# A change to a kernel

A Trainium2 kernel in raw Bass. Each change is traced through the code before it is run; then its result is given, and at the end why.

## The inputs

From the reference program:

~~~python
kernel_name = 'mk_sandwich_d1_jaxref_r8_205f3d'
~~~

The reference program's inputs, by name, type and shape:

~~~text
L0_attn_x: float32 [2, 1024, 128]
L0_attn_Wq: float32 [128, 128]
L0_attn_Wk: float32 [128, 128]
L0_attn_Wv: float32 [128, 256]
L0_attn_Wg: float32 [128, 256]
L0_attn_Wgk1: float32 [128, 16]
L0_attn_Wgk2: float32 [16, 128]
L0_attn_bgk2: float32 [128]
L0_attn_Wo: float32 [256, 128]
L0_attn_rms_w: float32 [64]
L0_ffn_wqkv: float32 [2, 128, 1536]
L0_ffn_q_scale: float32 [2, 64]
L0_ffn_k_scale: float32 [2, 64]
L0_ffn_wo: float32 [2, 512, 128]
L0_ffn_ln_g: float32 [2, 128]
L0_ffn_ln_b: float32 [2, 128]
L0_ffn_w1: float32 [2, 128, 682]
L0_ffn_b1: float32 [2, 682]
L0_ffn_w2: float32 [2, 341, 128]
L0_ffn_b2: float32 [2, 128]
~~~

## The kernel

This version passes the check below. Parts that the changes do not touch are left out, as marked.

~~~python
from contextlib import ExitStack
import concourse.bass as bass
from concourse import mybir
F32 = mybir.dt.float32
BF16 = mybir.dt.bfloat16
U32 = mybir.dt.uint32
ALU = mybir.AluOpType
ACT = mybir.ActivationFunctionType
AX = mybir.AxisListType
P = 128
EPS = 1e-5
LN2 = 0.6931471805599453
def wait(engine, semaphore, count):
    if isinstance(count, int) and count <= 0:
        return
    engine.wait_ge(semaphore, count)
def build_program(nc, x, Wq, Wk, Wv, Wg, Wgk1, Wgk2, bgk2, Wo, rms_w,
# ... lines 18 to 21 left out
    NT = B * TILES_PER_BATCH
# ... lines 23 to 27 left out
    DEPTH, _, QKV = wqkv.shape
# ... lines 29 to 33 left out
    HID = w2.shape[1]
    NJ = (HID + P - 1) // P
    ROWS = [min(P, HID - j * P) for j in range(NJ)]
    GROUP = 4
    assert B == 2 and D == P and 2 * CH == P and 2 * W == P
    ctx = ExitStack()
    with ctx:
        def sb(name, cols, dt=F32):
            return ctx.enter_context(nc.sbuf_tensor(name, [P, cols], dt))
# ... lines 43 to 58 left out
        scales = sb("scales", DEPTH * 2 * DH)
        wqk_sb = sb("wqk_sb", 2 * P)
        wvg_sb = sb("wvg_sb", 2 * GV)
# ... lines 62 to 70 stand in the diff
        wqkv_sb = sb("wqkv_sb", DEPTH * QKV)
        wo_sb = sb("wo_sb", DEPTH * PAIRS * D)
        w1_sb = sb("w1_sb", DEPTH * 2 * HID)
        w2_sb = sb("w2_sb", DEPTH * NJ * D)
        def b1_col(l, half, j):
            at = B1_AT + (l * 2 + half) * NJ + j
# ... lines 77 to 80 left out
        stream = [(ping, pong)[l % 2] for l in range(DEPTH + 1)]
# ... lines 82 to 85 left out
        hid = sb("hid", 2 * NJ * GROUP * P)
# ... lines 87 to 147 left out
        mv_z = sb("mv_z", 2)
        ln_z = sb("ln_z", 1)
        rstd_z = sb("rstd_z", 1)
        zn = sb("zn", 2 * P)
        gelu = sb("gelu", 2 * GROUP * P)
        st_o = sb("st_o", NT * 6)
        mv_o = sb("mv_o", NT * 2)
        ln_o = sb("ln_o", NT)
        rstd_o = sb("rstd_o", NT)
        shift_o = sb("shift_o", NT)
        ON_ACT = 6
        xo, res = x_in, stream[DEPTH - 1]
        d = sems("d_ident d_const d_masks d_x0 d_x1 d_low d_qk d_vg d_out_w d_gcols d_qkv d_cols d_scales d_tab d_ffn d_half d_out")
        s = sems(
# ... lines 162 to 166 left out
            "osq_ready oss_ready oln_ready or_ready og1_ready og2_ready ogt_done ogt_ready y_done y_stats y_aggr "
            "y_ln y_rstd yn_ready x1_ready f_stats f_aggr f_ln f_rstd xf_ready "
# ... lines 169 to 175 stand in the diff
            at = (n % B) * (T + 1) + (n // B) * P
            return h_t[:, at:at + P]
# ... lines 178 to 185 left out
        def iterate(engine, step, first=-2, end=NT + 2, before={}):
            for k in range(first, end):
                if k in before:
                    before[k]()
                step(k, k % 2)
        def staged(fn, k, parity, lag, *args):
            n = k + lag
            if isinstance(n, int) and not 0 <= n < NT:
                return
            fn(n, (parity + lag) % 2, *args)
# ... lines 196 to 202 stand in the diff
            return min(count, most) if isinstance(count, int) else count
        @block.sync
        def _(sp):
# ... lines 206 to 226 left out
            for l in range(DEPTH):
# ... lines 228 to 232 left out
            sp.dma_start(wqkv_sb[:, :].rearrange("p (l n) -> p l n", l=DEPTH),
                         wqkv.rearrange("l k n -> k l n")).then_inc(d["d_qkv"], 16)
            sp.dma_start(wo_sb[:, :].rearrange("p (l c n) -> p l c n", l=DEPTH, c=PAIRS),
                         wo.rearrange("l (c p) n -> p l c n", p=P)).then_inc(d["d_qkv"], 16)
            sp.dma_start(w1_sb[:, :].rearrange("p (l n) -> p l n", l=DEPTH),
                         w1.rearrange("l k n -> k l n")).then_inc(d["d_ffn"], 16)
            w2v = w2_sb[:, :].rearrange("p (l c n) -> p l c n", l=DEPTH, c=NJ)
            for l in range(DEPTH):
                sp.dma_start(w2v[:, l, 0:NJ - 1, :],
                             w2[l, 0:(NJ - 1) * P, :].rearrange("(c p) n -> p c n", p=P)).then_inc(d["d_ffn"], 16)
                sp.dma_start(w2v[0:ROWS[-1], l, NJ - 1, :], w2[l, (NJ - 1) * P:HID, :]).then_inc(d["d_ffn"], 16)
                sp.dma_start(w2v[ROWS[-1]:ROWS[-1] + 1, l, NJ - 1, :], b2[l:l + 1, :]).then_inc(d["d_ffn"], 16)
            for l in range(DEPTH):
                for n in range(NT):
                    N = NT * l + n
                    at = (n % 4) * D
                    sp.wait_ge(s["mid_ready"], N + 1)
                    wait(sp, s["zn_ready"], N - 3)
# ... lines 251 to 257 left out
            for g in range(NG - 1):
                sp.wait_ge(s["res_ready"], g + 1)
                for b in range(B):
                    t0 = g * GROUP // B
                    sp.dma_start(out[b, t0 * P:(t0 + GROUP // B) * P, :].rearrange("(t p) d -> p t d", p=P),
                                 ov[:, g * GROUP + b:(g + 1) * GROUP:B, :]).then_inc(d["d_out"], 16)
# ... lines 264 to 268 left out
            sp.wait_ge(d["d_out"], 16 * (B * (NG - 1) + 2))
        @block.gpsimd
        def _(pool):
# ... lines 272 to 277 left out
            with nc.allow_non_contiguous_dma(reason="per-partition columns of the small vectors"):
                pool.dma_start(columns[:, 4:4 + DEPTH], ln_g.rearrange("l p -> p l")).then_inc(d["d_cols"], 16)
                pool.dma_start(columns[:, 4 + DEPTH:4 + 2 * DEPTH],
                               ln_b.rearrange("l p -> p l")).then_inc(d["d_cols"], 16)
                for l in range(DEPTH):
                    for half in range(2):
                        at = B1_AT + (l * 2 + half) * NJ
                        pool.dma_start(columns[:, at:at + NJ - 1],
                                       b1[l, half * HID:half * HID + (NJ - 1) * P].rearrange("(j p) -> p j", p=P)
                                       ).then_inc(d["d_cols"], 16)
                        pool.dma_start(columns[0:ROWS[-1], at + NJ - 1:at + NJ],
                                       b1[l, half * HID + (NJ - 1) * P:(half + 1) * HID].rearrange("(p a) -> p a", a=1)
                                       ).then_inc(d["d_cols"], 16)
            pool.wait_ge(s["zero_pool"], 1)
            def cos_table(l):
                sc_b = scales[:, l * 2 * DH:(l + 1) * 2 * DH].unsqueeze(1).to_broadcast([P, TILES_PER_BATCH, 2 * DH])
                pool.tensor_tensor(cos_t[:, :].rearrange("p (t c) -> p t c", c=2 * DH),
                                   cos_base[:, :].rearrange("p (t c) -> p t c", c=2 * DH), sc_b, ALU.mult
                                   ).then_inc(s["cos_ready"], 1)
            def sin_table(l):
                sc_b = scales[:, l * 2 * DH:(l + 1) * 2 * DH].unsqueeze(1).to_broadcast([P, TILES_PER_BATCH, 2 * DH])
                pool.tensor_tensor(sin_t[:, :].rearrange("p (t c) -> p t c", c=2 * DH),
                                   sin_base[:, :].rearrange("p (t c) -> p t c", c=2 * DH), sc_b, ALU.mult
                                   ).then_inc(s["table_ready"], 1)
            def first_cos_table():
                pool.wait_ge(d["d_tab"], 2 * 16)
                pool.wait_ge(d["d_scales"], 2 * DEPTH * 16)
                cos_table(0)
            def gate_o(n, par):
# ... lines 307 to 309 left out
                pool.tensor_tensor(og2[:, par * GV:(par + 1) * GV], og1[:, :], silu[:, par * GV:(par + 1) * GV],
                                   ALU.mult).then_inc(s["og2_ready"], 1)
            def add_y(n, par):
                wait(pool, s["yn_ready"], n + 1)
                pool.tensor_tensor(tile_of(x_attn, n), tile_of(x_in, n), yn[:, :], ALU.add).then_inc(s["x1_ready"], 1)
# ... lines 315 to 317 left out
            iterate(pool, gla_step, before={2: first_cos_table, 3: lambda: sin_table(0)})
            pool.wait_ge(s["go_done"], NT)
            pool.wait_ge(s["x1_ready"], NT)
            for slot in range(2):
                at = (slot * NJ + NJ - 1) * GROUP * P
                ins = pool.memset(hid[ROWS[-1] // 32 * 32:P, at:at + GROUP * P], 1.0)
            ins.then_inc(s["ones_ready"], 1)
            pool.wait_ge(s["ones_ready"], 1)
            for l in range(DEPTH):
                base = NT * l
                def rotate_add(n, par):
                    N = base + n
                    wait(pool, s["rot_ready"], N + 1)
                    wait(pool, s["qkt_done"], N - 1)
                    wait(pool, s["vup_ready"], base + max(n - 1, 0))
                    a, b, o = (t.rearrange("p (h e r) -> p h e r", e=2, r=DH // 2) for t in
                               (rot1[:, :], rot2[:, :], qr[:, par * 2 * INNER:(par + 1) * 2 * INNER]))
                    pool.tensor_tensor(o, a, b[:, :, ::-1, :], ALU.add).then_inc(s["add_ready"], 1)
                def scale_qk(n, par):
# ... lines 337 to 339 left out
                    wait(pool, s["vup_ready"], base + max(n - 1, 0))
                    a = qr[:, par * 2 * INNER:(par + 1) * 2 * INNER].rearrange("p (h e) -> p h e", e=DH)
                    pool.tensor_tensor(a, a, inv[:, :].unsqueeze(2).to_broadcast([P, 2 * AH, DH]), ALU.mult
                                       ).then_inc(s["qr_ready"], 1)
                def mix_values(n, par):
# ... lines 345 to 348 left out
                    pool.tensor_scalar(v_mix[0:W, (n % 4) * W_:(n % 4 + 1) * W_], v_cur[0:W, par * W_:(par + 1) * W_],
                                       1.0, 0.0, ALU.mult, ALU.add).then_inc(s["vlow_ready"], 1)
                def keep_values(n, par):
# ... lines 352 to 357 left out
                    pool.tensor_scalar(v_mix[W:P, at:at + W_], v_cur[W:P, par * W_:(par + 1) * W_], 1.0, 0.0, ALU.mult, ALU.add
                                       ).then_inc(s["vup_ready"], 1)
                def step(k, par):
                    staged(scale_qk, k, par, 1)
# ... lines 362 to 373 stand in the diff
                pool.wait_ge(s["xo_ready"], min(2 * (g + 1), ON_ACT // 2))
                wait(pool, s["xo_act_ready"], (g + 1) * GROUP - ON_ACT)
                pool.tensor_tensor(res[:, c], xo[:, c], x_attn[:, c], ALU.add).then_inc(s["res_ready"], 1)
        @block.tensor
        def _(pe):
# ... lines 379 to 459 left out
            def transpose_o(n, par):
                wait(pe, s["og2_ready"], n + 1)
                wait(pe, s["ogt_ready"], n)
                for c in range(2):
                    ins = pe.transpose(b_og[:, c * P:(c + 1) * P],
                                       og2[:, par * GV + c * P:par * GV + (c + 1) * P], ident)
                ins.then_inc(s["ogt_done"], 1)
# ... lines 467 to 488 left out
            pe.wait_ge(d["d_ident"], 16)
            iterate(pe, gla_step)
# ... lines 491 to 497 stand in the diff
                    ins = mm(bank[block_banks(b)[half]][0:ROWS[j], :], w1_sb[:, at:at + ROWS[j]],
                             z_t[:, g * FB:(g + 1) * FB])
                ins.then_inc(s["h1_done"], 1)
            def hidden_products(m, g, half):
# ... lines 502 to 508 stand in the diff
                    o = bank[product_bank(g, half)][:, i * P:(i + 1) * P]
                    for j in range(NJ):
                        K = P if j < NJ - 1 else ROWS[j] + 1
                        at = ((G % 2) * NJ + j) * FB + i * P
# ... lines 513 to 528 stand in the diff
            pe.wait_ge(s["zero_pool"], 1)
            for l in range(DEPTH):
                base = NT * l
                wl = wqkv_sb[:, l * QKV:(l + 1) * QKV]
                def free_bank(n, gla, ffn, left=0):
                    if isinstance(n, int) and n == 0:
                        for name in gla if l == 0 else ():
                            pe.wait_ge(s[name], NT)
                        if l:
                            a_layer = {"hid_ready": NG * NJ, "ffn_ready": 2 * NG}[ffn]
                            pe.wait_ge(s[ffn], a_layer * l - left)
                def transpose_in(n, par):
                    N = base + n
                    free_bank(n, ("xnt_ready", "low_ready", "kabs_ready", "gmin_ready"), "hid_ready", NG * NJ - 4)
# ... lines 543 to 548 stand in the diff
                    wait(pe, s["z_ready"], N - 6)
                    pe.transpose(p_mix[:, 0:P], tile_of(stream[l], n), ident).then_inc(s["xtr_done"], 1)
                def project_qk(n, par):
                    N = base + n
                    wait(pe, s["ht_ready"], N + 1)
# ... lines 554 to 560 stand in the diff
                    N = base + n
                    free_bank(n, ("atm_ready",), "ffn_ready")
                    wait(pe, s["ht_ready"], N + 1)
                    wait(pe, s["vcur_ready"], N)
                    wait(pe, s["ot_ready"], N - 1)
                    mm(p_vo[:, :], h_cols(n), wl[:, 2 * INNER:3 * INNER]).then_inc(s["v_done"], 1)
                def transpose_qk(n, par):
                    N = base + n
                    free_bank(n, ("s1_ready", "s2_ready", "og1_ready"), "hid_ready")
                    wait(pe, s["qr_ready"], N + 1)
                    wait(pe, s["on_ready"], N - 1)
# ... lines 572 to 575 left out
                def scores(n, par):
# ... lines 577 to 581 left out
                    wait(pe, s["pt0_ready"], N)
                    wait(pe, s["pt1_ready"], N)
# ... lines 584 to 614 left out
                def weigh_values(n, par):
                    N = base + n
                    wait(pe, s["qkt_ready"], capped(N + 2, base + NT))
                    wait(pe, s["vcur_ready"], N + 1)
                    wait(pe, s["vlow_ready"], N + 1)
                    wait(pe, s["vup_ready"], base + max(n - 1, 0))
                    for a in range(2):
                        wait(pe, s[("pt0_ready", "pt1_ready")[a]], N + 1)
# ... lines 623 to 629 left out
                def transpose_o(n, par):
                    N = base + n
                    wait(pe, s["on_ready"], N + 1)
                    wait(pe, s["vcur_ready"], capped(N + 2, base + NT))
                    wait(pe, s["ot_ready"], N)
                    for c in range(PAIRS):
                        ins = pe.transpose(p_vo[:, c * P:(c + 1) * P], o_n[:, c * P:(c + 1) * P], ident)
                    ins.then_inc(s["ot_done"], 1)
                def project_o(n, par):
# ... lines 639 to 645 stand in the diff
                                 start=(c == 0), stop=(c == PAIRS - 1))
                    ins.then_inc(s["wo_done"], 1)
# ... lines 648 to 654 stand in the diff
                def attn_step(k, par):
                    staged(scores, k, par, 0)
# ... lines 657 to 660 left out
                    staged(project_o, k, par, -1)
                    staged(transpose_probs, k, par, 0)
# ... lines 663 to 693 stand in the diff
            b_xg, b_qk, b_vg, b_at, b_kv, b_o, b_og, b_y = bank
            def ln_of_x(n, par):
# ... lines 696 to 799 left out
            def gla_step(k, par):
# ... lines 801 to 821 left out
                staged(decay_of_q, k, par, 1)
                staged(gate_sigmoid, k, par, 0)
# ... lines 824 to 841 stand in the diff
                base = NT * l
                def copy_h_t(n, par):
                    N = base + n
                    at = (n % B) * (T + 1) + (n // B) * P
                    wait(act, s["xtr_done"], N + 1)
                    if n == 0:
                        wait(act, s["v_done"], base)
                        wait(act, s["qk_done"], base)
                    act.activation(h_t[0:D // 2, at:at + P], p_mix[0:D // 2, 0:P], ACT.Copy)
                    act.activation(h_t[D // 2:P, at + 1:at + 1 + P], p_mix[D // 2:P, 0:P], ACT.Copy
                                   ).then_inc(s["ht_ready"], 1)
                def squares(n, par):
                    N = base + n
                    wait(act, s["rot_ready"], N + 1)
                    wait(act, s["ss_ready"], N)
                    act.activation(sq[:, :], p_qk[:, :], ACT.Square).then_inc(s["sq_ready"], 1)
# ... lines 858 to 878 left out
                def copy_probs_t(n, par):
                    N = base + n
                    wait(act, s["pv_done"], N)
                    for a in range(2):
                        wait(act, s[("pt0_done", "pt1_done")[a]], N + 1)
                        act.activation(probs_t[:, a * 512:(a + 1) * 512], p_sc[:, a * 512:(a + 1) * 512], ACT.Copy
                                       ).then_inc(s[("pt0_ready", "pt1_ready")[a]], 1)
                def copy_o_t(n, par):
                    N = base + n
                    wait(act, s["ot_done"], N + 1)
                    wait(act, s["wo_done"], N)
                    act.activation(o_t[:, :], p_vo[:, :], ACT.Copy).then_inc(s["ot_ready"], 1)
                def copy_v_cur(n, par):
# ... lines 892 to 895 left out
                    wait(act, s["vup_ready"], N - 1)
# ... lines 897 to 899 left out
                def ln_of_z(n, par):
                    N = base + n
                    wait(act, s["z_aggr"], N + 1)
                    act.activation(ln_z[:, :], mv_z[:, 1:2], ACT.Ln, bias=eps_col).then_inc(s["z_ln"], 1)
                def rstd_of_z(n, par):
                    N = base + n
                    wait(act, s["z_ln"], N + 1)
                    wait(act, s["zn_ready"], N)
                    act.activation(rstd_z[:, :], ln_z[:, :], ACT.Exp, scale=-0.5).then_inc(s["z_rstd"], 1)
                def copy_z_t(n, par):
                    N = base + n
                    wait(act, s["zt_done"], N + 1)
                    act.activation(z_t[:, bass.ds(n * P, P)], p_mix[:, 3 * P:4 * P], ACT.Identity,
                                   bias=lnb_col[l], scale=lng_col[l]).then_inc(s["z_ready"], 1)
                def attn_step(k, par):
                    staged(ln_of_squares, k, par, 1)
                    staged(inverse_norms, k, par, 1)
                    staged(copy_o_t, k, par, -1)
                    if k + 3 > 1:
                        staged(copy_h_t, k, par, 3)
# ... lines 920 to 922 left out
                    staged(rstd_of_z, k, par, -2)
                    staged(copy_qk_t, k, par, 1)
                    staged(copy_probs_t, k, par, 0)
# ... lines 926 to 939 stand in the diff
                act.activation(ln_o[:, n0:n1], mv_o[:, 2 * n0 + 1:2 * n1:2], ACT.Ln, bias=eps_col
                               ).then_inc(s["lno_ready"], 1)
                act.wait_ge(s["lno_ready"], i + 1)
                act.activation(rstd_o[:, n0:n1], ln_o[:, n0:n1], ACT.Exp, scale=-0.5).then_inc(s["rstdo_ready"], 1)
                if i == 0:
                    act.wait_ge(s["shifto_ready"], 1)
                    for n in range(ON_ACT, NT - GROUP):
                        act.activation(tile_of(xo, n), tile_of(stream[DEPTH], n), ACT.Identity,
                                       bias=shift_o[:, n:n + 1], scale=rstd_o[:, n:n + 1]
                                       ).then_inc(s["xo_act_ready"], 1)
        @block.vector
# ... lines 951 to 956 stand in the diff
            for buf in (kg_tok, a_t):
                ins = dve.memset(buf[:, :], 0.0)
# ... lines 959 to 970 left out
            def normalise_x(n, par):
                wait(dve, s["x_rstd"], n + 1)
                wait(dve, s["xt_done"], n - 1)
                dve.tensor_scalar(xn[:, par * P:(par + 1) * P], tile_of(x_in, n), mv_x[:, 2 * par:2 * par + 1],
                                  rstd_x[:, par:par + 1], ALU.subtract, ALU.mult).then_inc(s["xn_ready"], 1)
# ... lines 976 to 981 left out
            def gate_silu(n, par):
                wait(dve, s["gsig_ready"], n + 1)
                wait(dve, s["og2_ready"], n - 1)
                dve.tensor_tensor(silu[:, par * GV:(par + 1) * GV], b_vg[:, GV:2 * GV], g_sig[:, :], ALU.mult
                                  ).then_inc(s["silu_ready"], 1)
            def decay_min(n, par):
# ... lines 988 to 992 left out
                dve.tensor_scalar(gk_min[:, :], b_xg[:, P:2 * P], bgk2_col, 0.0, ALU.add, ALU.min
# ... lines 994 to 1000 left out
            def decay_cumulate(n, par):
# ... lines 1002 to 1006 left out
                dve.tensor_tensor_scan(cum[:, :], keep, logsig[:, :], 0.0, ALU.mult, ALU.add
                                       ).then_inc(s["cum_ready"], 1)
            def decay_last(n, par):
                wait(dve, s["cum_ready"], n + 1)
                wait(dve, s["decg_ready"], n)
                dve.tensor_scalar(last16[:, :], cum[:, CH - 1:P:CH], GATE, None, ALU.mult).then_inc(s["last_ready"], 1)
            def decay_q(n, par):
# ... lines 1014 to 1017 left out
                for h in range(GH):
                    r = slice(h * GDK, (h + 1) * GDK)
                    ins = dve.scalar_tensor_tensor(out=qg[r, (par * GH + h) * P:(par * GH + h + 1) * P],
                                                   in0=b_qk[r, 0:P], scalar=float(GDK) ** -0.5, in1=dec_q[r, :],
                                                   op0=ALU.mult, op1=ALU.mult)
                ins.then_inc(s["qg_ready"], 1)
            def decay_k(n, par):
# ... lines 1025 to 1027 left out
                dve.tensor_tensor(kd[:, par * P:(par + 1) * P], b_qk[:, P:2 * P], dec_k[:, :], ALU.mult
                                  ).then_inc(s["kd_ready"], 1)
            def decay_kg(n, par):
# ... lines 1031 to 1033 left out
                dve.tensor_tensor(kg[:, :], b_qk[:, P:2 * P], dec_g[:, :], ALU.mult).then_inc(s["kg_ready"], 1)
# ... lines 1035 to 1041 left out
            def state_1(n, par):
# ... lines 1043 to 1047 left out
                dve.scalar_tensor_tensor(out=st[:, GDV:2 * GDV], in0=st[:, 0:GDV], scalar=dlast[:, 2 * par:2 * par + 1],
                                         in1=b_kv[:, P:P + GDV], op0=ALU.mult, op1=ALU.add).then_inc(s["s1_ready"], 1)
            def state_2(n, par):
# ... lines 1051 to 1053 left out
                dve.scalar_tensor_tensor(out=st[:, 0:GDV], in0=st[:, GDV:2 * GDV],
                                         scalar=dlast[:, 2 * par + 1:2 * par + 2],
                                         in1=b_kv[:, P + GDV:P + 2 * GDV], op0=ALU.mult, op1=ALU.add
                                         ).then_inc(s["s2_ready"], 1)
            def sum_o(n, par):
                wait(dve, s["osq_ready"], n + 1)
                wait(dve, s["oln_ready"], n)
                dve.tensor_reduce(o_ss[:, :], o_sq[:, :].rearrange("p (h v) -> p h v", h=GH), AX.X, ALU.add
                                  ).then_inc(s["oss_ready"], 1)
            def scale_o(n, par):
                wait(dve, s["or_ready"], n + 1)
                wait(dve, s["og2_ready"], n)
                dve.tensor_tensor(og1[:, :].rearrange("p (h v) -> p h v", h=GH),
                                  b_o[:, 0:GV].rearrange("p (h v) -> p h v", h=GH),
                                  o_r[:, :].unsqueeze(2).to_broadcast([P, GH, GDV]), ALU.mult).then_inc(s["og1_ready"], 1)
# ... lines 1069 to 1074 left out
            def normalise_y(n, par):
                wait(dve, s["y_rstd"], n + 1)
                wait(dve, s["x1_ready"], n)
                dve.tensor_scalar(yn[:, :], b_y[:, 0:D], mv_y[:, 0:1], rstd_y[:, :], ALU.subtract, ALU.mult
# ... lines 1079 to 1085 left out
            def normalise_f(n, par):
                wait(dve, s["f_rstd"], n + 1)
                dve.tensor_scalar(tile_of(stream[0], n), tile_of(x_attn, n), mv_f[:, 0:1], rstd_f[:, :],
                                  ALU.subtract, ALU.mult).then_inc(s["xf_ready"], 1)
# ... lines 1090 to 1113 left out
            iterate(dve, gla_step, end=NT + 1)
            def add_ffn(m, g, half):
                G = m * NG + g
                n0 = g * GROUP + 2 * half
                dve.wait_ge(s["h2_done"], 2 * G + half + 1)
                dve.tensor_tensor(stream[m + 1][:, n0 * D:(n0 + 2) * D],
                                  bank[product_bank(g, half)][:, half * 2 * D:(half + 1) * 2 * D],
                                  middle[:, (n0 + 2) * D:(n0 + 4) * D], ALU.add).then_inc(s["ffn_ready"], 1)
                if m == DEPTH - 1:
                    dve.wait_ge(s["ffn_ready"], 2 * G + half + 1)
                    for n in (n0, n0 + 1):
                        dve.bn_stats(st_o[:, 6 * n:6 * n + 6], tile_of(stream[m + 1], n)).then_inc(s["sto_ready"], 1)
                    for n in (n0, n0 + 1):
                        dve.wait_ge(s["sto_ready"], n + 1)
                        dve.bn_aggr(mv_o[:, 2 * n:2 * n + 2], st_o[:, 6 * n:6 * n + 6]).then_inc(s["mvo_ready"], 1)
            def normalise_out(n):
                dve.wait_ge(s["rstdo_ready"], 1 if n < NT - GROUP else 2 + (n - (NT - GROUP)) // 2)
                for m in (n, n + 1):
# ... lines 1132 to 1140 stand in the diff
                            dve.wait_ge(s["ones_ready"], 1)
                        if j == 0:
                            wait(dve, s["h2_done"], 2 * (m * NG + g - 1))
                        at = (((m * NG + g) % 2) * NJ + j) * FB
                        dve.scalar_tensor_tensor(out=hid[0:ROWS[j], at:at + FB],
                                                 in0=bank[block_banks(g * NJ + j)[0]][0:ROWS[j], :], scalar=b1_col(m, 0, j),
                                                 in1=gelu[0:ROWS[j], (i % 2) * FB:(i % 2 + 1) * FB],
# ... lines 1148 to 1168 stand in the diff
            dve.tensor_copy(masks_bf[:, :], consts[:, 3 * P:6 * P]).then_inc(s["cast_consts"], 1)
            dve.wait_ge(s["zero_pool"], 1)
            for l in range(DEPTH):
                base = NT * l
                def rotate(n, par):
                    N = base + n
                    if n == 0:
                        dve.wait_ge(s["table_ready"], l + 1)
                    wait(dve, s["qk_done"], N + 1)
                    wait(dve, s["add_ready"], N)
                    x = p_qk[:, :].rearrange("p (i h e) -> p i h e", i=2, e=DH)
                    for table, o in ((cos_t, rot1), (sin_t, rot2)):
                        tab = table[:, (n // B) * 2 * DH:(n // B + 1) * 2 * DH].rearrange("p (i e) -> p i e", i=2)
                        ins = dve.tensor_tensor(o[:, :].rearrange("p (i h e) -> p i h e", i=2, e=DH), x,
                                                tab.unsqueeze(2).to_broadcast([P, 2, AH, DH]), ALU.mult)
                    ins.then_inc(s["rot_ready"], 1)
                def sum_squares(n, par):
                    N = base + n
                    wait(dve, s["sq_ready"], N + 1)
                    wait(dve, s["ssc_ready"], N)
                    dve.tensor_reduce(ss[:, :], sq[:, :].rearrange("p (h e) -> p h e", e=DH), AX.X, ALU.add
                                      ).then_inc(s["ss_ready"], 1)
                def bound_squares(n, par):
                    N = base + n
                    wait(dve, s["ss_ready"], N + 1)
                    wait(dve, s["ssl_ready"], N)
                    dve.tensor_scalar(ssc[:, :], ss[:, :], 1e-24, None, ALU.max).then_inc(s["ssc_ready"], 1)
# ... lines 1196 to 1203 left out
                def subtract_max(n, par, a):
# ... lines 1205 to 1207 left out
                    dve.tensor_tensor(heads_of(probs, a, par * AH * P), heads_of(p_sc, a),
                                      neg_max[:, a * PAIRS:(a + 1) * PAIRS].unsqueeze(2).to_broadcast([P, PAIRS, P]), ALU.add
# ... lines 1210 to 1213 left out
                def row_reciprocals(n, par):
                    N = base + n
                    wait(dve, s["pv_done"], N + 1)
                    wait(dve, s["on_ready"], N)
                    dve.reciprocal(row_rec[:, :].rearrange("p (a c e) -> p a c e", a=2, e=1), weighed(DH, 1)
                                   ).then_inc(s["rec_ready"], 1)
                def normalise_o(n, par):
                    N = base + n
                    wait(dve, s["rec_ready"], N + 1)
                    wait(dve, s["ot_done"], N)
                    dve.tensor_tensor(o_n[:, :].rearrange("p (c a e) -> p a c e", a=2, e=DH), weighed(0, DH),
                                      row_rec[:, :].rearrange("p (a c) -> p a c", a=2).unsqueeze(3)
                                      .to_broadcast([P, 2, PAIRS, DH]), ALU.mult).then_inc(s["on_ready"], 1)
                def add_attention(n, par):
                    N = base + n
                    wait(dve, s["wo_done"], N + 1)
                    dve.tensor_tensor(middle[:, bass.ds((n + 2) * D, D)], p_mix[:, P:2 * P], tile_of(stream[l], n),
                                      ALU.add).then_inc(s["mid_ready"], 1)
                def stats_z(n, par):
                    N = base + n
                    wait(dve, d["d_half"], 48 * (N + 1))
                    wait(dve, s["z_aggr"], N)
                    dve.bn_stats(st_z[:, :], hcat[:, n % 4 * P:(n % 4 + 1) * P]).then_inc(s["z_stats"], 1)
                def aggregate_z(n, par):
                    N = base + n
                    wait(dve, s["z_stats"], N + 1)
                    wait(dve, s["zn_ready"], N)
                    dve.bn_aggr(mv_z[:, :], st_z[:, :]).then_inc(s["z_aggr"], 1)
                def normalise_z(n, par):
                    N = base + n
                    wait(dve, s["z_rstd"], N + 1)
                    wait(dve, s["zt_done"], N - 1)
                    dve.tensor_scalar(zn[:, par * P:(par + 1) * P], hcat[:, n % 4 * P:(n % 4 + 1) * P], mv_z[:, 0:1],
                                      rstd_z[:, :], ALU.subtract, ALU.mult).then_inc(s["zn_ready"], 1)
                def attn_step(k, par):
                    staged(row_reciprocals, k, par, -1)
                    staged(normalise_o, k, par, -1)
# ... lines 1251 to 1254 left out
                    staged(stats_z, k, par, -2)
                    staged(aggregate_z, k, par, -2)
                    staged(rotate, k, par, 2)
                    staged(normalise_z, k, par, -2)
# ... lines 1259 to 1273 stand in the diff
                c = slice(n * D, (n + 2) * D)
                dve.tensor_tensor(res[:, c], xo[:, c], x_attn[:, c], ALU.add).then_inc(s["last_res_ready"], 1)
# ... lines 1276 to 1290 left out
def rotary_tables(n, dh, window, qk_scale):
    import numpy as np
    half = np.arange(0, dh, 2, dtype=np.float32)
    freq = (np.float32(1.0) / np.power(np.float32(10000.0), half / np.float32(dh))).astype(np.float32)
# ... lines 1295 to 1297 left out
    base = ((half + np.float32(0.4 * dh)) / np.float32(1.4 * dh)).astype(np.float64)
# ... lines 1299 to 1304 left out
        both = np.stack([g * sc * qk_scale, g / sc], axis=1)
# ... lines 1306 to 1326 left out
~~~

## The check

Each version is built for the chip and then run in the instruction-level simulator with its race detector on. The run must end, and the outputs must be finite and agree with the reference within bounds. A version can fail by a data race, a semaphore race, a deadlock, NaN or inf, wrong values, a read of memory that it has not written, or a refusal by the build. The simulator fills memory that was never written with NaN and refuses most reads of bytes that still belong to an earlier tile.

## Change 1, to the kernel above

~~~diff
--- before.py
+++ after.py
@@ -62,9 +62,11 @@
         wgk1_sb = sb("wgk1_sb", RANK)
         wgk2_sb = sb("wgk2_sb", P)
         wout_sb = sb("wout_sb", 2 * D)
+        rstd_half = sb("rstd_half", 1)
         columns = sb("columns", 4 + 2 * DEPTH + DEPTH * 2 * NJ)
         bgk2_col, rms_col = columns[:, 0:1], columns[:, 1:2]
         eps_col, norm_bias_col = columns[:, 2:3], columns[:, 3:4]
+        half_power = rstd_half[:, :]
         lng_col = [columns[:, 4 + l:5 + l] for l in range(DEPTH)]
         lnb_col = [columns[:, 4 + DEPTH + l:5 + DEPTH + l] for l in range(DEPTH)]
         B1_AT = 4 + 2 * DEPTH
@@ -169,7 +171,7 @@
             "table_ready cos_ready xtr_done ht_ready qk_done rot_ready sq_ready ss_ready ssc_ready ssl_ready inv_ready "
             "add_ready qr_ready qkt_done qkt_ready v_done vcur_ready vlow_ready vup_ready sc_done max_ready sub_ready "
             "p_ready pt0_done pt1_done pt0_ready pt1_ready pv_done rec_ready on_ready ot_done ot_ready wo_done mid_ready "
-            "z_stats z_aggr z_ln z_rstd zn_ready zt_done z_ready "
+            "z_stats z_aggr z_ln z_rstd half_ready zn_ready zt_done z_ready "
             "ones_ready h1_done gelu_ready hid_ready h2_done ffn_ready sto_ready mvo_ready "
             "lno_ready rstdo_ready shifto_ready xo_ready xo_act_ready res_ready last_res_ready")
         def h_cols(n):
@@ -196,7 +198,7 @@
         NG, FB = NT // GROUP, GROUP * P
         LAST = NT - 1
         def block_banks(i):
-            return ((1, 2), (6, 7), (4, 5), (0, 3))[i] if i < 4 else ((6, 7), (4, 5))[i % 2]
+            return ((1, 2), (6, 7), (4, 5), (1, 2))[i] if i < 4 else ((6, 7), (4, 5))[i % 2]
         def product_bank(g, half):
             return 7 if (g, half) == (NG - 1, 1) else 3
         def capped(count, most):
@@ -362,12 +364,21 @@
                     staged(mix_values, k, par, 0)
                     staged(keep_values, k, par, 0)
                     staged(rotate_add, k, par, 2)
+                def rstd_of_z(n):
+                    N = base + n
+                    wait(pool, s["z_ln"], N + 1)
+                    wait(pool, s["zn_ready"], N)
+                    pool.tensor_tensor(rstd_z[:, :], ln_z[:, :], half_power, ALU.pow).then_inc(s["z_rstd"], 1)
                 iterate(pool, step, first=-2, end=NT)
                 if l + 1 < DEPTH:
                     pool.wait_ge(s["rot_ready"], base + NT)
                     pool.wait_ge(s["vup_ready"], base + NT)
                     cos_table(l + 1)
                     sin_table(l + 1)
+                pool.wait_ge(s["half_ready"], 1)
+                pool.wait_ge(s["vup_ready"], base + NT)
+                for n in (NT - 2, NT - 1):
+                    rstd_of_z(n)
             pool.wait_ge(s["vup_ready"], DEPTH * NT)
             for g in range(NT // GROUP - 1):
                 c = slice(g * GROUP * D, (g + 1) * GROUP * D)
@@ -491,7 +502,9 @@
             def hidden_block(m, g, j):
                 i = (m * NG + g) * NJ + j
                 b = g * NJ + j
-                if b > 3:
+                if j == 0:
+                    pe.wait_ge(s["z_ready"], NT * m + (g + 1) * GROUP)
+                if b >= 3:
                     pe.wait_ge(s["hid_ready"], i - 1 if b > 5 else i - 2)
                 for half in (1, 0):
                     at = m * 2 * HID + half * HID + j * P
@@ -502,7 +515,7 @@
                 G = m * NG + g
                 pe.wait_ge(s["hid_ready"], (G + 1) * NJ)
                 if (g, half) == (0, 0):
-                    pe.wait_ge(s["hid_ready"], (G + 1) * NJ + 1)
+                    pe.wait_ge(s["ot_ready"], NT * (m + 1))
                 elif product_bank(g, half) == product_bank(0, 0):
                     wait(pe, s["ffn_ready"], 2 * G + half)
                 for i in (2 * half, 2 * half + 1):
@@ -513,16 +526,15 @@
                         ins = mm(o, hid[0:K, at:at + P], w2_sb[0:K, (m * NJ + j) * D:(m * NJ + j + 1) * D],
                                  start=(j == 0), stop=(j == NJ - 1))
                 ins.then_inc(s["h2_done"], 1)
-            def feed_forward(m, *first_tile):
-                pe.wait_ge(s["z_ready"], NT * (m + 1))
-                for g in range(NG):
+            def feed_forward(m, groups, beside):
+                for g in groups:
                     for j in range(NJ):
-                        if g == NG - 2 and j > 0 and first_tile:
-                            first_tile[j - 1]()
-                        if g > 0:
-                            hidden_block(m, g, j)
+                        for fn in beside.get((g, j), ()):
+                            fn()
+                        hidden_block(m, g, j)
                         if g > 0 and j > 0:
                             hidden_products(m, g - 1, j - 1)
+            def last_products(m):
                 hidden_products(m, NG - 1, 0)
                 hidden_products(m, NG - 1, 1)
             pe.wait_ge(d["d_qkv"], 32)
@@ -543,6 +555,8 @@
                     if l == 0:
                         pe.wait_ge(s["xf_ready"], n + 1)
                     elif n in (0, 2, GROUP):
+                        if n == 0:
+                            pe.wait_ge(s["z_ready"], base)
                         pe.wait_ge(s["ffn_ready"], 2 * NG * (l - 1) + {0: 1, 2: 2, GROUP: 2 * NG}[n])
                     wait(pe, s["ht_ready"], N)
                     wait(pe, s["mid_ready"], N - 4)
@@ -554,7 +568,7 @@
                     wait(pe, s["sq_ready"], N)
                     wait(pe, s["rot_ready"], N)
                     free_bank(n, ("qg_ready", "kd_ready", "kg_ready", "v_ready", "silu_ready"), "hid_ready",
-                              NG * NJ - 1)
+                              NG * NJ - 4)
                     mm(p_qk[:, 0:INNER], h_cols(n), wl[:, 0:INNER])
                     mm(p_qk[:, INNER:2 * INNER], h_cols(n), wl[:, INNER:2 * INNER]).then_inc(s["qk_done"], 1)
                 def project_v(n, par):
@@ -639,7 +653,7 @@
                     N = base + n
                     wait(pe, s["ot_ready"], N + 1)
                     wait(pe, s["ht_ready"], capped(N + 5, base + NT))
-                    wait(pe, s["z_ready"], N - 2)
+                    wait(pe, s["z_ready"], N - 2 if n < NT - 1 else N - 1)
                     wait(pe, s["mid_ready"], N)
                     for c in range(PAIRS):
                         ins = mm(p_mix[:, P:2 * P], o_t[:, c * P:(c + 1) * P], wo_sb[:, (l * PAIRS + c) * D:(l * PAIRS + c + 1) * D],
@@ -648,7 +662,7 @@
                 def transpose_z(n, par):
                     N = base + n
                     wait(pe, s["zn_ready"], N + 1)
-                    wait(pe, s["mid_ready"], capped(N + 3, base + NT))
+                    wait(pe, s["mid_ready"], base + min(n + 3 if n < NT - 3 else n + 2, NT))
                     wait(pe, s["ht_ready"], capped(N + 7, base + NT))
                     wait(pe, s["z_ready"], N)
                     pe.transpose(p_mix[:, 3 * P:4 * P], zn[:, par * P:(par + 1) * P], ident).then_inc(s["zt_done"], 1)
@@ -663,31 +677,39 @@
                     staged(project_v, k, par, 1)
                     staged(transpose_z, k, par, -3)
                     staged(weigh_values, k, par, 0)
-                def early_blocks():
-                    if l == 0:
-                        pe.wait_ge(d["d_ffn"], 16 * 7)
-                    pe.wait_ge(s["z_ready"], base + GROUP)
-                    pe.wait_ge(s["rot_ready"], base + NT)
-                    pe.wait_ge(s["sq_ready"], base + NT)
-                    hidden_block(l, 0, 0)
-                    pe.wait_ge(s["pt0_ready"], base + NT)
-                    pe.wait_ge(s["pt1_ready"], base + NT)
-                    hidden_block(l, 0, 1)
-                def last_early_block():
-                    pe.wait_ge(s["on_ready"], base + NT)
-                    hidden_block(l, 0, 2)
+                def drain():
+                    last = NT - 1
+                    def first_block():
+                        transpose_z(last - 2, (last - 2) % 2)
+                        if l == 0:
+                            pe.wait_ge(d["d_ffn"], 16 * 7)
+                        pe.wait_ge(s["rot_ready"], base + NT)
+                        pe.wait_ge(s["sq_ready"], base + NT)
+                    def second_block():
+                        transpose_o(last, last % 2)
+                        pe.wait_ge(s["pt0_ready"], base + NT)
+                        pe.wait_ge(s["pt1_ready"], base + NT)
+                    def third_block():
+                        project_o(last, last % 2)
+                        pe.wait_ge(s["on_ready"], base + NT)
+                    feed_forward(l, (0, 1), {(0, 0): (first_block,), (0, 1): (second_block,), (0, 2): (third_block,),
+                                             (1, 0): (lambda: transpose_z(last - 1, (last - 1) % 2),),
+                                             (1, 2): (lambda: transpose_z(last, last % 2),)})
                 def enter():
                     transpose_in(0, 0)
                 def enter_on():
                     project_qk(0, 0)
                     transpose_in(1, 1)
                 if l:
-                    feed_forward(l - 1, enter, enter_on)
+                    feed_forward(l - 1, range(2, NG), {(NG - 2, 1): (enter,), (NG - 2, 2): (enter_on,)})
+                    last_products(l - 1)
                 else:
                     enter()
                     enter_on()
-                iterate(pe, attn_step, first=-1, end=NT + 3, before={NT: early_blocks, NT + 1: last_early_block})
-            feed_forward(DEPTH - 1)
+                iterate(pe, attn_step, first=-1, end=NT)
+                drain()
+            feed_forward(DEPTH - 1, range(2, NG), {})
+            last_products(DEPTH - 1)
         @block.scalar
         def _(act):
             act.preload_act_table_set("natural_log_exp_and_others")
@@ -824,18 +846,17 @@
                 staged(square_o, k, par, 0)
             act.wait_ge(s["col_consts"], 2)
             iterate(act, gla_step, end=NT + 1)
-            def feed_forward(m, *first_tile):
-                for g in range(NG):
+            def feed_forward(m, groups, beside):
+                for g in groups:
                     for j in range(NJ):
-                        if first_tile and (g, j) in ((NG - 2, 1), (NG - 1, 0), (NG - 1, 2)):
-                            first_tile[{(NG - 2, 1): 0, (NG - 1, 0): 1, (NG - 1, 2): 2}[g, j]]()
+                        for fn in beside.get((g, j), ()):
+                            fn()
                         i = (m * NG + g) * NJ + j
                         act.wait_ge(s["h1_done"], i + 1)
                         wait(act, s["hid_ready"], i - 1)
                         act.activation(gelu[0:ROWS[j], (i % 2) * FB:(i % 2 + 1) * FB],
                                        bank[block_banks(g * NJ + j)[1]][0:ROWS[j], :], ACT.Gelu, bias=b1_col(m, 1, j)
                                        ).then_inc(s["gelu_ready"], 1)
-                act.preload_act_table_set("natural_log_exp_and_others")
             act.wait_ge(s["zero_pool"], 1)
             act.wait_ge(d["d_cols"], 10 * 16)
             for l in range(DEPTH):
@@ -926,14 +947,25 @@
                     staged(squares, k, par, 2)
                     staged(copy_v_cur, k, par, 1)
                     staged(copy_z_t, k, par, -3)
+                def drain():
+                    last = NT - 1
+                    copy_z_t(last - 2, (last - 2) % 2)
+                    act.preload_act_table_set("gelu_and_others")
+                    feed_forward(l, (0, 1), {(0, 1): (lambda: copy_o_t(last, last % 2),),
+                                             (1, 0): (lambda: copy_z_t(last - 1, (last - 1) % 2),),
+                                             (1, 2): (lambda: copy_z_t(last, last % 2),)})
                 if l:
-                    feed_forward(l - 1, lambda: copy_h_t(0, 0), lambda: copy_h_t(1, 1), lambda: squares(0, 0))
+                    feed_forward(l - 1, range(2, NG), {(NG - 2, 1): (lambda: copy_h_t(0, 0),), (NG - 1, 0): (lambda: copy_h_t(1, 1),),
+                                                       (NG - 1, 2): (lambda: squares(0, 0),)})
+                    act.preload_act_table_set("natural_log_exp_and_others")
                 else:
                     for stage, n in ((copy_h_t, 0), (copy_h_t, 1), (ln_of_y, LAST), (rstd_of_y, LAST),
                                      (ln_of_f, LAST), (rstd_of_f, LAST), (squares, 0)):
                         stage(n, n % 2)
-                iterate(act, attn_step, first=-1, end=NT + 4)
-            feed_forward(DEPTH - 1)
+                iterate(act, attn_step, first=-1, end=NT)
+                drain()
+            feed_forward(DEPTH - 1, range(2, NG), {})
+            act.preload_act_table_set("natural_log_exp_and_others")
             bounds = [0] + list(range(NT - GROUP, NT + 1, 2))
             for i, (n0, n1) in enumerate(zip(bounds, bounds[1:])):
                 act.wait_ge(s["mvo_ready"], n1)
@@ -951,6 +983,7 @@
         def _(dve):
             dve.memset(eps_col, EPS).then_inc(s["col_consts"], 1)
             dve.memset(norm_bias_col, 15 * LN2).then_inc(s["col_consts"], 1)
+            dve.memset(half_power, -0.5).then_inc(s["half_ready"], 1)
             for buf in (qg, state):
                 ins = dve.memset(buf[:, :], 0.0)
             ins.then_inc(s["zero_dve"], 1)
@@ -1132,9 +1165,11 @@
                     ins = dve.tensor_scalar(tile_of(xo, m), tile_of(stream[DEPTH], m), mv_o[:, 2 * m:2 * m + 1],
                                             rstd_o[:, m:m + 1], ALU.subtract, ALU.mult)
                 ins.then_inc(s["xo_ready"], 1)
-            def feed_forward(m, *first_tile):
-                for g in range(NG):
+            def feed_forward(m, groups, beside):
+                for g in groups:
                     for j in range(NJ):
+                        for fn in beside.get((g, j), ()):
+                            fn()
                         i = (m * NG + g) * NJ + j
                         dve.wait_ge(s["gelu_ready"], i + 1)
                         if i == 0:
@@ -1148,21 +1183,13 @@
                                                  op0=ALU.add, op1=ALU.mult).then_inc(s["hid_ready"], 1)
                         if g and j > 0:
                             add_ffn(m, g - 1, j - 1)
-                    if first_tile and g == NG - 2:
-                        for stage in first_tile[0]:
-                            stage(0, 0)
-                if m == DEPTH - 1:
-                    dve.wait_ge(s["rstdo_ready"], 1)
-                    dve.scalar_tensor_tensor(out=shift_o[:, 0:NT - GROUP], in0=mv_o[:, 0:2 * (NT - GROUP):2], scalar=-1.0,
-                                             in1=rstd_o[:, 0:NT - GROUP], op0=ALU.mult, op1=ALU.mult
-                                             ).then_inc(s["shifto_ready"], 1)
-                    for n in range(0, ON_ACT, 2):
-                        normalise_out(n)
-                for half in range(2):
-                    for stage in first_tile[half + 1:half + 2]:
-                        for fn in stage:
-                            fn(0, 0)
-                    add_ffn(m, NG - 1, half)
+            def out_of_first_groups():
+                dve.wait_ge(s["rstdo_ready"], 1)
+                dve.scalar_tensor_tensor(out=shift_o[:, 0:NT - GROUP], in0=mv_o[:, 0:2 * (NT - GROUP):2], scalar=-1.0,
+                                         in1=rstd_o[:, 0:NT - GROUP], op0=ALU.mult, op1=ALU.mult
+                                         ).then_inc(s["shifto_ready"], 1)
+                for n in range(0, ON_ACT, 2):
+                    normalise_out(n)
             dve.wait_ge(d["d_cols"], 10 * 16)
             dve.wait_ge(d["d_masks"], 16)
             dve.tensor_copy(ident_bf[:, :], ident).then_inc(s["cast_consts"], 1)
@@ -1259,15 +1286,38 @@
                     staged(add_attention, k, par, -1)
                     staged(sum_squares, k, par, 2)
                     staged(bound_squares, k, par, 2)
+                def variance_z(n, par):
+                    N = base + n
+                    wait(dve, s["z_aggr"], N + 1)
+                    wait(dve, s["z_rstd"], N)
+                    dve.tensor_scalar(ln_z[:, :], mv_z[:, 1:2], EPS, None, ALU.add).then_inc(s["z_ln"], 1)
+                def normalised(n):
+                    for stage in (stats_z, aggregate_z, variance_z, normalise_z):
+                        stage(n, n % 2)
+                def drain():
+                    last = NT - 1
+                    def last_outputs():
+                        row_reciprocals(last, last % 2)
+                        normalise_o(last, last % 2)
+                    feed_forward(l, (0, 1), {(0, 0): (last_outputs,), (0, 1): (lambda: normalised(last - 1),),
+                                             (0, 2): (lambda: add_attention(last, last % 2),), (1, 1): (lambda: normalised(last),)})
                 if l:
-                    feed_forward(l - 1, (rotate,), (sum_squares, bound_squares), ())
+                    feed_forward(l - 1, range(2, NG), {(NG - 1, 0): (lambda: rotate(0, 0),)})
+                    sum_squares(0, 0)
+                    bound_squares(0, 0)
+                    add_ffn(l - 1, NG - 1, 0)
+                    add_ffn(l - 1, NG - 1, 1)
                 else:
                     for stage, n in ((stats_y, LAST), (aggregate_y, LAST), (normalise_y, LAST), (stats_f, LAST),
                                      (aggregate_f, LAST), (rotate, 0), (normalise_f, LAST), (sum_squares, 0),
                                      (bound_squares, 0)):
                         stage(n, n % 2)
-                iterate(dve, attn_step, first=-1, end=NT + 3)
-            feed_forward(DEPTH - 1)
+                iterate(dve, attn_step, first=-1, end=NT)
+                drain()
+            feed_forward(DEPTH - 1, range(2, NG), {})
+            out_of_first_groups()
+            add_ffn(DEPTH - 1, NG - 1, 0)
+            add_ffn(DEPTH - 1, NG - 1, 1)
             for n in range(NT - GROUP, NT, 2):
                 normalise_out(n)
                 dve.wait_ge(s["xo_ready"], (ON_ACT + n - (NT - GROUP)) // 2 + 1)
~~~

### Trace

1. The diff in order:
   - SBUF gains `rstd_half`, one fp32 column, aliased as `half_power`. Semaphore `half_ready` is new.
   - `block_banks(3)` moves from (0, 3) to (1, 2).
   - Pool gains `rstd_of_z` for tiles NT-2 and NT-1, after the next tables.
   - PE `hidden_block` waits on `z_ready` per group and on `hid_ready` from b = 3. The first product waits on `ot_ready`. `feed_forward` takes groups and a `beside` map, and `last_products` is split off.
   - `transpose_in(0)` adds a `z_ready` wait. `project_qk` and the `p_mix` waits change.
   - PE, ACT and DVE loops end at NT, followed by a `drain` that runs FFN groups 0 and 1.
   - ACT moves its table loads. DVE gains a memset, `variance_z` and `out_of_first_groups`.

2. Sizes. `16 * 7` for `d_ffn` is one load plus three per layer, so DEPTH = 2. The bank table and `j - 1` halves fit NJ = 3. Group indices from `range(2, NG)` with `(NG - 2, 1)` need NG of at least 4; NT = 16, NG = 4 is used below. The growth in SBUF is one column.

3. Are all stages still run once with the loops cut at NT? With k ending at 15:
   - Lag -1 reaches 14, lag -2 reaches 13, lag -3 reaches 12.
   - PE drains `transpose_z` 13, 14, 15 and `transpose_o`/`project_o` 15.
   - ACT drains `copy_z_t` 13, 14, 15 and `copy_o_t` 15.
   - DVE drains reciprocal, `normalise_o` and `add_attention` 15, and z tiles 14, 15.
   - ACT's z statistics end at 13, while DVE plus Pool supply 14 and 15.

   A few staged calls are left out; the printed lags agree with this set.

4. Banks of the hidden blocks. Block 3 reuses (1, 2) and waits `hid_ready` i - 2 = 1, so block 0 has been consumed: DVE reads bank 1 and the gelu precedes it. Blocks 4 and 5 wait 2 and 3, which frees blocks 1 and 2. Block 6 on (6, 7) waits i - 1 = 5, past block 4. Block 7 waits 6, past block 5. Blocks 0 to 2 keep the old waits on `rot_ready`/`sq_ready`, `pt0`/`pt1`, and `on_ready`. No two engines meet in one bank here.

5. Bank 3 as product bank. The removed wait (`G+1)*NJ + 1`) protected block 3's old half. The new one, `ot_ready` >= NT*(m+1), covers the last `copy_o_t` read of `p_vo`. In layer 1 `project_v` waited for all of `ffn_ready`, so layer 0's bank readers are also behind it. Bank 7 takes (3, 1) after `hid_ready` 12, past block 10.

6. `p_mix`, one bank read by both ACT and DVE.
   - `transpose_z(13)` waits `mid_ready` min(15, 16) = 15, so `add_attention(14)` has finished.
   - `project_o(15)` waits `z_ready` N - 1 = 14, so `copy_z_t(13)` has finished.
   - `transpose_z(14)` waits `mid_ready` 16 and `z_ready` 14.
   - `transpose_z(15)` waits `z_ready` 15.
   - Layer 1's `transpose_in(0)` waits `z_ready` 16.

   At each handover the reader is done before PE writes, and the Trainium skill makes two engines on one bank and quadrant an error, so these counts are needed and present.

7. Could the drain deadlock? First trips:
   - PE (0,0): `transpose_z(13)` needs `zn_ready` 14, from DVE k = 15. Block 0 needs `z_ready` 4.
   - DVE (0,0): outputs of tile 15, then hid 1.
   - PE (0,1): `transpose_o(15)` needs `on_ready` 16, just produced. ACT (0,1) copies it before gelu 2.
   - DVE (0,1): `normalised(14)` needs `d_half` 48*15, `z_rstd` 14 (ACT) then 15 (Pool).
   - PE (0,2): `project_o(15)` needs `ot_ready` 16 and `z_ready` 14, both earlier. DVE (0,2) adds it, making `mid_ready` 16.

   Pool reaches its new code once rotations and `vup_ready` finish; neither depends on the FFN. No cycle so far.

8. Second group:
   - PE (1,0): `transpose_z(14)` needs `zn_ready` 15 and `mid_ready` 16, both earlier on DVE. ACT (1,0) copies it.
   - DVE (1,1): `normalised(15)` needs SP's transfers, `zt_done` 15 from PE (1,0), and Pool's `z_rstd` 16.
   - PE (1,2): `transpose_z(15)` needs `zn_ready` 16, issued before DVE's hid 5.
   - The product (0,0) at PE (1,1) needs hid 3. The product (0,1) needs `ffn_ready` 1, which DVE gives at (1,1).

   Each need lies earlier in this order, so it closes.

9. Entry to layer 1. PE (2,1) transposes tile 0 after `ffn_ready` 1. ACT (2,1) copies it before its gelu. `project_qk` needs `hid_ready` 12 - 8 = 4, matching block 3's new use of banks 1 and 2. DVE rotates at (3,0), ACT squares at (3,2), and the DVE sums after its loop. `table_ready` 2 comes from Pool before its z work.

10. Could `z_ln` and `z_rstd`, now raised by two engines each, be a semaphore race? ACT stops at 14. `variance_z(14)` waits `z_rstd` 14 before raising `z_ln` to 15, and Pool waits 15 before raising `z_rstd` to 15. Layer 1's ACT step waits `z_aggr` 17, behind `zn_ready` 16 and so behind Pool's last increment. Every increment is chained.

11. Data of that chain. `ln_z` is rewritten by DVE only after `z_rstd` N. `rstd_z` is rewritten by Pool after `zn_ready` N. `half_power` is written by DVE's memset and guarded by `half_ready`. `mv_z` is protected by `zn_ready` N in `aggregate_z`. The value is (variance + EPS)^-0.5, equal to exp(-0.5 ln). All three Pool operands are [P, 1] fp32 in SBUF. The Trainium skill does not say whether Pool takes `pow`; nothing printed forbids it.

12. `hid` and `z_t`. Slot G % 2 is guarded by `h2_done` 2*(G-1); layer 1's G = 4 waits 6, covering G = 2. DVE's first hid still waits `ones_ready`. Each group's z columns are guarded by `z_ready` 4(g+1). An alias with `hid` in the omitted allocations cannot be judged.

13. Tables. ACT's Ln and Exp work, as printed, ends before the gelu load. Copies, Identity and Square follow under it; the skill describes cheap functions as present in every set. The Ln set returns before layer 1's loop and before the output statistics. `shift_o` and `xo` keep their waits on `rstdo_ready`.

14. Weighing: no fault follows from the printed lines. The riskiest access is PE's `project_o(15)` write into `p_mix` beside `copy_z_t(13)`, closed by `z_ready` "N - 1". The residue is Pool `pow` and unseen aliases. The forecast is a pass.

Verdict before the run: it passes the check (chance of passing: 83 in 100).

### Result

The version passed the check. It also gave the right result on a Trainium2 chip.

## Why change 1 passed

A near version failed with a data race:

~~~text
RaceCondition: Serialization hazard (Pool instruction with Q7 core 0 reading SBUF partitions 64-79 then Pool instruction with Q7 core 4 reading SBUF partitions 64-79): the earlier instruction is Pool instruction #188 and engine Pool is only synchronized with Pool instructions through #187 when the current instruction issues; two Q7 cores both reading, or both writing, the same 16 SBUF partitions at the same time can corrupt data and hang the Pool engine (seen on trn2 hardware). Make the Pool engine wait for the earlier instruction's completion before it issues the current one.
Earlier instruction:
[cut]
~~~

From that version to this one:

~~~diff
--- before.py
+++ after.py
@@ -377,4 +377,5 @@
                     sin_table(l + 1)
                 pool.wait_ge(s["half_ready"], 1)
+                pool.wait_ge(s["vup_ready"], base + NT)
                 for n in (NT - 2, NT - 1):
                     rstd_of_z(n)
~~~

The easiest place to break is Pool's queue in the last layer. `keep_values` reads `v_cur[W:P, ...]`, and `2 * W == P` makes its start 64, so core 0 serves partitions 64-79. `rstd_of_z` reads `ln_z[:, :]` and `half_power` from partition 0, so core 4 serves 64-79. The message states the rule: two Q7 cores reading the same 16 partitions at once can corrupt data and hang Pool, unless Pool waits for the earlier instruction to complete.

Nothing else supplies that wait. `weigh_values` needs only `base + max(n - 1, 0)`, so the final `keep_values` of a layer has no such consumer, and the `z_ln` chain does not imply it. In layer 0 the block under `if l + 1 < DEPTH` waits `vup_ready` for `base + NT`; the last layer skips that block. The added `pool.wait_ge(s["vup_ready"], base + NT)` covers both.

The near version lacks only this line. Its message shows core 0 then core 4, both reading 64-79, with Pool synchronized only through #187. Pool instruction #188 is likely the last layer's final `keep_values`, followed by `rstd_of_z`; the message does not name them.

The rest of the drain rests on counted waits, such as `N - 1` in `project_o`.

The trace in hindsight. The forecast was right, but the closest risk was missed: steps 10 and 11 check the semaphores and data of `rstd_of_z`, and never its Pool neighbour `keep_values`. Step 7 mentions that Pool starts after "`vup_ready`" without saying what that wait protects. Steps 6 to 9 carry the pass through the bank handovers and the drain order.

One number is false. Step 8 says `normalised(15)` needs "`zt_done` 15 from PE (1,0)". `normalise_z` waits `N - 1`, which is 14, raised by `transpose_z(13)` at PE (0,0); the conclusion stands.

The result settles the doubts on Pool's `pow` (step 11) and on a possible `hid` alias (step 12). Step 3 rested partly on left-out staged calls.

To carry over. When a change adds a Pool instruction starting at partition 0 after one starting at partition 64, check on every loop trip, including the one that skips a conditional block, that Pool waits for the earlier one's completion semaphore.
